# A change to a kernel

A Trainium2 kernel in Tile. Each change is traced through the code before it is run; then its result is given, and at the end why.

## The inputs

The reference program's inputs, by name, type and shape:

~~~text
L0_attn_x: float32 [2, 1024, 128]
L0_attn_Wq: float32 [128, 128]
L0_attn_Wk: float32 [128, 128]
L0_attn_Wv: float32 [128, 128]
L0_attn_Wo: float32 [128, 128]
L0_attn_W_down_kv: float32 [128, 32]
L0_attn_W_up_k: float32 [32, 128]
L0_attn_W_up_v: float32 [32, 128]
L0_ffn_router_w: float32 [160, 128]
L0_ffn_expert_bias: float32 [160]
L0_ffn_w_gate: float32 [160, 64, 128]
L0_ffn_w_down: float32 [160, 128, 64]
L0_ffn_w_gate_shared: float32 [64, 128]
L0_ffn_w_down_shared: float32 [128, 64]
L1_attn_M_init: float32 [128, 128]
L1_attn_eta_w: float32 [128]
L1_attn_eta_b: float32 [1]
L1_attn_alpha_w: float32 [128]
L1_attn_alpha_b: float32 [1]
L1_attn_gate_w: float32 [128]
L1_attn_gate_b: float32 [1]
L1_attn_vg_w1: float32 [128, 128]
L1_attn_vg_w2: float32 [128, 128]
L1_ffn_gate_w: float32 [8, 128]
L1_ffn_w13_weight: float32 [8, 512, 128]
L1_ffn_w2_weight: float32 [8, 128, 256]
~~~

## The kernel

This version passes the check below. Parts that the changes do not touch are left out, as marked.

~~~python
from contextlib import ExitStack
import concourse.bass as bass
import concourse.tile as tile
from concourse import mybir
from concourse.masks import make_identity
from concourse._compat import with_exitstack
F32 = mybir.dt.float32
I32 = mybir.dt.int32
BF16 = mybir.dt.bfloat16
AF = mybir.ActivationFunctionType
ALU = mybir.AluOpType
AX = mybir.AxisListType
PSUM = bass.MemoryType.PSUM
P = 128
B, S = 2, 1024
T = B * S
NT = T // P
NB = T // 512
NH, HD, DL = 16, 8, 32
NG = NH // 4
KT = S // P
CLAMP = 10000.0
DECAY = 0.01 * 0.01
SCALE = 1.0 / (128.0**0.5 + 1e-08)
NE, INTER0 = 160, 64
ROUTED_SCALE = 2.5
SENT = 8
SOME = 96
MORE = 128
PAGES = NE + MORE
FAR = -3.0e38
ONE = 32 * P * PAGES
ROUND = 1.5 * 2.0**23
CH = 64
NCH = S // CH
NE1, INTER1 = 8, 256
EPS = 1e-05
LIMIT = 2000.0
def attention_general(tc, small, xnT, wq_sb, wk_sb, wv_sb, wdn_sb, wuk_sb, wuv_sb, wo_sb,
                      ident, x_sb, ln_stats):
    nc = tc.nc
    with tc.tile_pool(name="gaw", bufs=1) as aw, tc.tile_pool(name="ga2", bufs=2) as a2, \
            tc.tile_pool(name="gps_s", bufs=2, space=PSUM) as ps_s, \
            tc.tile_pool(name="gps_t", bufs=2, space=PSUM) as ps_t, \
            tc.tile_pool(name="gps_o", bufs=1, space=PSUM) as ps_o, \
            tc.tile_pool(name="gps_m", bufs=1, space=PSUM) as ps_m:
        NF = 2 * S - P
        dec = aw.tile([P, NF], F32, tag="dec", name="dec")
        nc.gpsimd.iota(dec, pattern=[[-1, NF]], base=S - P, channel_multiplier=1,
                       allow_small_or_imprecise_dtypes=True)
        nc.scalar.activation(dec, dec, AF.Abs)
        nc.scalar.activation(dec, dec, AF.Exp, scale=-DECAY)
        for b in range(B):
            qT = aw.tile([P, NG, S], F32, tag="qT", name=f"qT_{b}")
            kT = aw.tile([P, NG, S], F32, tag="kT", name=f"kT_{b}")
            vv = aw.tile([P, KT, NG * P], F32, tag="vv", name=f"vv_{b}")
            for blk in range(2):
                cols = slice(b * S + blk * 512, b * S + (blk + 1) * 512)
                own = slice(blk * 512, (blk + 1) * 512)
                for g in range(NG):
                    pq = ps_t.tile([P, 512], F32, tag="t", name="pq")
                    nc.tensor.matmul(pq, wq_sb[:, g, :], xnT[:, cols], start=True, stop=True)
                    nc.scalar.mul(qT[:, g, own], pq, SCALE)
                pkv = ps_m.tile([P, 512], F32, tag="m", name="pkv")
                nc.tensor.matmul(pkv, wk_sb, xnT[:, cols], start=True, stop=False)
                nc.tensor.matmul(pkv, wv_sb, xnT[:, cols], start=False, stop=True)
                kvT = a2.tile([P, 512], F32, tag="kvT", name="kvT")
                nc.vector.tensor_copy(kvT, pkv)
                pl = ps_m.tile([DL, 512], F32, tag="m", name="pl")
                nc.tensor.matmul(pl, wdn_sb, kvT, start=True, stop=True)
                latT = a2.tile([DL, 512], F32, tag="latT", name="latT")
                nc.vector.tensor_copy(latT, pl)
                for g in range(NG):
                    pk = ps_t.tile([P, 512], F32, tag="t", name="pk")
                    nc.tensor.matmul(pk, wuk_sb[:, g, :], latT, start=True, stop=True)
                    nc.vector.tensor_copy(kT[:, g, own], pk)
                for i in range(4):
                    pv = ps_t.tile([P, 512], F32, tag="t", name="pv")
                    nc.tensor.matmul(pv, latT[:, i * P : (i + 1) * P], wuv_sb, start=True, stop=True)
                    nc.scalar.copy(vv[:, 4 * blk + i, :], pv)
            def scores(qt, h, rs):
                g, j = divmod(h, 4)
                rows = slice(32 * j, 32 * j + 32)
                sc = ps_s.tile([P, S], F32, tag="s", name="sc")
# ... lines 85 to 88 left out
                e = a2.tile([P, S], F32, tag="e", name="e", bufs=3)
                nc.vector.tensor_scalar(e, sc, -CLAMP, CLAMP, ALU.max, ALU.min)
                m = small.tile([P, 1], F32, tag="m", name="m")
# ... lines 92 to 94 left out
                nm = small.tile([P, 1], F32, tag="nm", name="nm")
# ... lines 96 to 98 left out
            def turned(e):
                et = a2.tile([P, KT, P], F32, tag="et", name="et", bufs=5)
                for c in range(2):
                    pt = ps_t.tile([P, 4, P], F32, tag="t", name="pt_e")
                    for i in range(4):
                        kt = 4 * c + i
                        nc.tensor.transpose(pt[:, i, :], e[:, kt * P : (kt + 1) * P], ident)
                    nc.scalar.copy(et[:, 4 * c : 4 * c + 4, :], pt)
                return et
            def values(g, o_ps, ets):
                for kt in range(KT):
                    for j in range(4):
                        c = (4 * g + j) * 32
                        nc.tensor.matmul(o_ps[32 * j : 32 * j + 32, g, :], vv[:, kt, c : c + 32],
                                         ets[j][:, kt, :], start=(kt == 0), stop=(kt == KT - 1))
            def projected(qt, o_ps, rs):
                t = b * KT + qt
                ri = small.tile([P, NH], F32, tag="ri", name="ri")
                nc.vector.reciprocal(ri, rs)
                rb = a2.tile([P, NH, 32], F32, tag="rb", name="rb", bufs=1)
                nc.gpsimd.tensor_copy(rb, ri.unsqueeze(2).to_broadcast([P, NH, 32]))
                pr = ps_m.tile([P, NG, P], F32, tag="m", name="pr")
                for g in range(NG):
                    nc.tensor.transpose(pr[:, g, :], rb[:, 4 * g : 4 * g + 4, :], ident)
                r_sb = a2.tile([P, NG, P], F32, tag="r_sb", name="r_sb", bufs=1)
                nc.scalar.copy(r_sb, pr)
                oT = a2.tile([P, NG, P], F32, tag="oT", name="oT")
                nc.vector.tensor_mul(oT, o_ps, r_sb)
                po = ps_m.tile([P, P], F32, tag="m", name="po")
                for g in range(NG):
                    nc.tensor.matmul(po, oT[:, g, :], wo_sb[:, g, :],
                                     start=(g == 0), stop=(g == NG - 1))
                nc.vector.tensor_add(x_sb[:, t, :], x_sb[:, t, :], po)
                ln_stats(t)
# ... lines 133 to 135 left out
            for n in range(len(todo) + 1):
                if n < len(todo):
                    qt, h = todo[n]
                    if h == 0:
                        state[qt] = (ps_o.tile([P, NG, P], F32, tag="o", name="o_ps"),
                                     small.tile([P, NH], F32, tag="rs", name="rs"), [])
# ... lines 142 to 150 left out
def attention_bounded(tc, small, xnT, wq_sb, wkc, wvc, wo_sb, ident, x_sb, ln_stats,
                      up, dn, oh8, eps_t, route0, scattered):
    nc = tc.nc
    with tc.tile_pool(name="bw", bufs=1) as bw, tc.tile_pool(name="bk", bufs=1) as bk, \
            tc.tile_pool(name="bv", bufs=2) as bv, tc.tile_pool(name="bq", bufs=3) as bq, \
            tc.tile_pool(name="be", bufs=4) as be, tc.tile_pool(name="bo", bufs=2) as bo, \
            tc.tile_pool(name="ps_a", bufs=2, space=PSUM) as ps_a, \
            tc.tile_pool(name="ps_b", bufs=4, space=PSUM) as ps_b, tc.manual_schedule():
        def btile(shape, name):
            return bw.tile(shape, F32, tag=name, name=name)
# ... lines 161 to 165 left out
        vvs = [bv.tile([P, KT, NH + 1, 16], F32, tag="vv", name=f"vv{b}") for b in range(B)]
# ... lines 167 to 172 left out
        def pair(name):
            return ps_a.tile([P, 2, 512], F32, tag="a", name=name)
        def keys(b, g):
            kl[b, g] = bk.tile([P, S], F32, tag=f"kl{g}", name=f"kl{b}{g}")
            ku[b, g] = bk.tile([P, S], F32, tag=f"ku{g}", name=f"ku{b}{g}")
# ... lines 178 to 186 left out
            else:
                for blk in range(2):
                    own = slice(blk * 512, (blk + 1) * 512)
                    raw = bq.tile([P, 512], F32, tag="raw", name="kraw", bufs=2)
# ... lines 191 to 193 left out
        def values(b):
            pv = pair("pv")
            for i in range(KT):
                t = b * KT + i
                nc.tensor.matmul(pv[:, i // 4, (i % 4) * P : (i % 4 + 1) * P],
                                 xnT[:, t * P : (t + 1) * P], wvc, start=True, stop=True)
            for h in range(2):
                nc.scalar.copy(vvs[b][:, 4 * h : 4 * h + 4, 0:NH, 0:HD],
                               pv[:, h, :].rearrange("p (a h d) -> p a h d", a=4, d=HD))
        def second():
            own = x_sb[:, KT:NT, :]
            x1 = be.tile([P, KT, P], F32, tag="e", name="x1")
            nm, r, sq = [bq.tile([P, KT], F32, tag=f"s{n}", name=f"s{n}", bufs=1)
# ... lines 207 to 222 left out
            for blk in range(2):
                pt = ps_b.tile([P, 512], F32, tag="b", name="pt")
# ... lines 225 to 231 left out
        def queries(u):
            b, qb, g = units[u]
            own = slice(qb * 512, (qb + 1) * 512)
            pq = ps_b.tile([P, 512], F32, tag="b", name="pq")
            nc.tensor.matmul(pq, wq_sb[:, g, :], xnT[:, b * S + qb * 512 : b * S + (qb + 1) * 512],
                             start=True, stop=True)
            ql[u] = bq.tile([P, 512], F32, tag="ql", name="ql")
            qu[u] = bq.tile([P, 512], F32, tag="qu", name="qu")
            mp[u] = bq.tile([P, 4, 4, 2], F32, tag="mp", name="mp")
# ... lines 241 to 243 left out
            else:
                raw = bq.tile([P, 512], F32, tag="raw", name="qraw", bufs=2)
# ... lines 246 to 248 left out
        def shift(u):
            pm = ps_b.tile([P, 512], F32, tag="b", name="pm")
            for i in range(4):
                nc.tensor.transpose(pm[:, i * P : (i + 1) * P],
                                    pad[:, i, :, :].rearrange("p a b -> p (a b)"), ident)
            ms = bq.tile([P, 512], F32, tag="raw", name="ms", bufs=2)
            nc.scalar.copy(ms, pm)
            nc.gpsimd.tensor_add(qu[u], qu[u], ms)
            nc.gpsimd.tensor_add(ql[u], ql[u], ms)
        def largest(u, i, half):
# ... lines 259 to 262 left out
            if u == 0 and half:
                sa = [ps_b.tile([P, 512], F32, tag="b", name="sf") for _ in range(2)]
# ... lines 265 to 274 left out
            def after():
                if u == 0 and half:
                    for j in range(2):
                        nc.vector.tensor_reduce(mp[u][:, qt, 2 * half + j : 2 * half + j + 1, kb],
                                                sa[j], AX.X, ALU.max)
                else:
                    nc.vector.tensor_reduce(mp[u][:, qt, 2 * half : 2 * half + 2, kb], pa,
                                            AX.X, ALU.max)
            return todo, after
        def tile_of(u, k):
            return (4 * units[u][1] + k - FIRST) % KT
        FIRST = 4
        def rows_of(half, j):
            return slice(64 * half + 32 * j, 64 * half + 32 * j + 32)
        def other(u):
# ... lines 290 to 299 left out
            eo[u] = be.tile([P, 4, 512], F32, tag="eo", name="eo", bufs=1)
            for half in range(2):
                nc.scalar.activation(eo[u][:, 2 * half : 2 * half + 2, :], ps[half], AF.Exp)
        def exps(u, k, half):
            b, qb, g = units[u]
            kt = tile_of(u, k)
            if half == 1:
                es[u, k] = be.tile([P, 4, 512], F32, tag="e", name="e")
            e = es[u, k]
            ps = [ps_b.tile([P, 512], F32, tag="b", name="sb") for _ in range(2)]
# ... lines 310 to 317 left out
            def after():
                for j in range(2):
                    nc.scalar.activation(e[:, 2 * half + j, :], ps[j], AF.Exp)
            return todo, after
        def whole(u, k):
            cols = slice((k - FIRST) * P, (k - FIRST + 1) * P)
            nc.vector.copy_predicated(es[u, k][:, :, cols],
                                      upp.bitcast(I32).unsqueeze(1).to_broadcast([P, 4, P]),
                                      eo[u][:, :, cols])
        def both(*work):
            work = [w for w in work if w]
            for n in range(0, max((len(w[0]) for w in work), default=0), 2):
                for w in work:
                    for out, lhs, rhs in w[0][n : n + 2]:
                        nc.tensor.matmul(out, lhs, rhs, start=True, stop=True)
            for w in work:
                w[1]()
        def product(u, k):
# ... lines 336 to 338 left out
            o_ps = ps_b.tile([P, 512], F32, tag="b", name="o_ps")
# ... lines 340 to 344 left out
            if k == 1:
                od[u] = bo.tile([P, 512], F32, tag="od", name="od")
                nc.scalar.copy(od[u], o_ps)
            elif k == 2:
                os[u] = bo.tile([P, 512], F32, tag="o", name="o")
# ... lines 350 to 352 left out
            else:
                part = bo.tile([P, 512], F32, tag="part", name="part", bufs=1)
# ... lines 355 to 358 left out
        def sums(u):
            ps = ps_b.tile([P, 512], F32, tag="b", name="ps_r")[:, 0:16]
            for i in range(4):
                nc.tensor.matmul(ps[:, 4 * i : 4 * i + 4], os[u][:, i * P : (i + 1) * P],
                                 ident[:, HD::32], start=True, stop=True)
            ri = bo.tile([P, 16], F32, tag="ri", name="ri")
            nc.vector.reciprocal(ri, ps)
            ris[u] = bo.tile([P, 16, 32], F32, tag="rb", name="rb", bufs=1)
            nc.gpsimd.tensor_copy(ris[u], ri.unsqueeze(2).to_broadcast([P, 16, 32]))
        def divided(u):
            b, qb, g = units[u]
            pd = ps_b.tile([P, 512], F32, tag="b", name="pd")
            for i in range(4):
                nc.tensor.transpose(pd[:, i * P : (i + 1) * P],
                                    ris[u][:, 4 * i : 4 * i + 4, :].rearrange("p a b -> p (a b)"),
                                    ident)
            oT[g] = os[u]
            if g < NG - 1:
                oT[g] = bo.tile([P, 512], F32, tag=f"oT{g}", name=f"oT{g}", bufs=1)
            nc.vector.tensor_mul(oT[g], os[u], pd)
        def projected(u, po):
            b, qb, g = units[u]
            for i in range(4):
                for k in range(NG):
                    nc.tensor.matmul(po[:, i * P : (i + 1) * P], oT[k][:, i * P : (i + 1) * P],
                                     wo_sb[:, k, :], start=(k == 0), stop=(k == NG - 1))
            t = b * KT + 4 * qb
            nc.vector.tensor_add(x_sb[:, t : t + 4, :], x_sb[:, t : t + 4, :],
                                 po.rearrange("p (a b) -> p a b", a=4))
            for i in range(4):
                ln_stats(t + i)
        LEAD, N, U = 11, 9, len(units)
        when = [1, 2, 3, 4, 5, 6, 7, 8, 9, 10, 11, 12, 13, 14, 15, 16]
        routes = [route0(i, lambda name: ps_b.tile([P, 512], F32, tag="b", name=name))
                  for i in range(NB - 1)]
        sent = [scattered(i, 0, 32 if i < NB - 2 else SENT) for i in range(NB - 1)]
# ... lines 395 to 398 left out
        for s in range(-LEAD, end + 4):
# ... lines 400 to 432 left out
            for blk in range(NB - 1):
                o = s - (N * (4 * blk + 5) + 2)
                for _ in range(when.count(o)):
                    next(routes[blk])
            blk = (s - (N * 5 + 2 + when[-1] + 1)) // (4 * N)
            if 0 <= blk < NB and s < end:
                for g in sent[: blk + 1]:
                    if next(g, sent) is not sent:
                        break
        sums(U - 1)
        divided(U - 1)
        projected(U - 1, pair("po")[:, 0, :])
@with_exitstack
def model(ctx, tc, x, wq, wk, wv, wo, wdown, wupk, wupv, rw, ebias, wg, wd, wgs, wds,
          m0, etaalpha, eta_b, alpha_b, gw, gate_b, vg1, vg2, gw1, w13, w2, out):
    nc = tc.nc
    const = ctx.enter_context(tc.tile_pool(name="const", bufs=1))
    def cst(shape, name):
        return const.tile(shape, F32, tag=name, name=name)
    def load(ap, shape, name):
        w = cst(shape, name)
        nc.sync.dma_start(w, ap)
        return w
# ... lines 456 to 467 left out
    small = ctx.enter_context(tc.tile_pool(name="small", bufs=4))
    def ln_stats(t):
        st = small.tile([P, 6], F32, tag="st", name=f"st_{t}")
        nc.vector.bn_stats(st, x_sb[:, t, :])
        nc.vector.bn_aggr(mv[:, t, :], st)
    def ln_block(psum, xnT, blk, xn_of):
        pt = psum.tile([P, 4, P], F32, tag="m", name="pt")
        for i in range(4):
            t = 4 * blk + i
            xn = xn_of(t)
            nc.vector.tensor_scalar(xn, x_sb[:, t, :], mv[:, t, 0:1], rstd[:, t : t + 1],
                                    ALU.subtract, ALU.mult)
            nc.tensor.transpose(pt[:, i, :], xn, ident)
        nc.scalar.copy(xnT[:, blk * 512 : (blk + 1) * 512], pt.rearrange("p a b -> p (a b)"))
    fd = ctx.enter_context(tc.tile_pool(name="fd", bufs=1, space=bass.MemoryType.DRAM))
    xs = fd.tile([P * PAGES, P], F32, tag="xs", name="xs")
    ys = fd.tile([P * PAGES, P], F32, tag="ys", name="ys")
    wt = fd.tile([P * NE, P], F32, tag="wt", name="wt")
    l0w = ExitStack()
    rt = l0w.enter_context(tc.tile_pool(name="rt", bufs=1))
    def rtile(shape, name, dtype=F32):
        return rt.tile(shape, dtype, tag=name, name=name)
# ... lines 490 to 504 left out
    nc.gpsimd.iota(page, pattern=[[0, 1]], base=NE, channel_multiplier=1,
                   allow_small_or_imprecise_dtypes=True)
# ... lines 507 to 511 left out
    nc.gpsimd.iota(cur, pattern=[[1, NE]], base=1, channel_multiplier=0,
                   allow_small_or_imprecise_dtypes=True)
# ... lines 514 to 544 left out
        for _ in range(3):
# ... lines 546 to 630 left out
    def scattered(i, first, end):
        for n in range(first, end):
            j, k = divmod(n, 8)
            nc.gpsimd.memset(between, 0.0)
            s = nc.gpsimd.indirect_dma_start(
                xs, bass.IndirectOffsetOnAxis(ap=idx[:, 4 * i + j, k : k + 1], axis=0),
                xn_[i][:, j, :], None).ins
            tc.declare_no_dep(s, group="rows", reason="no row is given out twice")
            tc.add_to_no_dep_group("rows", s)
            scatters.append(s)
            yield
    with tc.tile_pool(name="aw", bufs=1) as aw:
        def aload(ap, shape, name):
            w = aw.tile(shape, F32, tag=name, name=name)
            nc.sync.dma_start(w, ap)
            return w
# ... lines 647 to 660 left out
        gw_sb = load(gw, [P, 1], "gw_sb")
        ebc = load(eta_b.partition_broadcast(P), [P, 1], "ebc")
        abc = load(alpha_b.partition_broadcast(P), [P, 1], "abc")
        gbc = load(gate_b.partition_broadcast(P), [P, 1], "gbc")
# ... lines 665 to 667 left out
        gw1_sb = load(gw1, [P, NE1], "gw1_sb")
        zeros = cst([P, P], "zeros")
        nc.gpsimd.memset(zeros, 0.0)
        xsr = xs.rearrange("(r n) d -> r n d", n=PAGES)
        for i in range(0, PAGES, 18):
            nc.sync.dma_start(xsr[:, i : i + 18, :], zeros.unsqueeze(1).to_broadcast([P, 18, P]))
        ysr = ys.rearrange("(r n) d -> r n d", n=PAGES)
        for i in range(NE + SOME, PAGES, 16):
            nc.sync.dma_start(ysr[:, i : i + 16, :], zeros.unsqueeze(1).to_broadcast([P, 16, P]))
        wtr = wt.rearrange("(e p) c -> p e c", p=P)
        wgr = wg.rearrange("p (e c) -> p e c", c=INTER0)
        wdr = wd.rearrange("(e p) d -> p e d", p=INTER0)
        for i in range(0, NE, 40):
            own = slice(i, i + 40)
            nc.sync.dma_start(wtr[:, own, 0:INTER0], wgr[:, own, :])
            for h in range(2):
                half = slice(64 * h, 64 * h + 64)
                nc.sync.dma_start(wtr[half, own, INTER0:P], wdr[:, own, half])
        xnT = aw.tile([P, T], F32, tag="xnT", name="xnT")
        wkc = aw.tile([P, NG, P], F32, tag="wkc", name="wkc")
        wvc = aw.tile([P, P], F32, tag="wvc", name="wvc")
        up = aw.tile([P, S], F32, tag="up", name="up")
        dn = aw.tile([P, S], F32, tag="dn", name="dn")
        oh8 = aw.tile([P, 1], F32, tag="oh8", name="oh8")
        with tc.tile_pool(name="a0", bufs=2) as a0, \
                tc.tile_pool(name="ps_0", bufs=2, space=PSUM) as ps_0, tc.manual_schedule():
            def once(shape, name, dtype=F32):
                return a0.tile(shape, dtype, tag=name, name=name, bufs=1)
# ... lines 696 to 708 left out
            pw = ps_0.tile([P, P], F32, tag="m", name="pw")
# ... lines 710 to 713 left out
            pw1 = ps_0.tile([DL, P], F32, tag="m", name="pw1")
# ... lines 715 to 717 left out
            def xn_of(t):
                return a0.tile([P, P], F32, tag="xn", name=f"xn_{t}", bufs=4)
            pwk = ps_0.tile([P, NG * P], F32, tag="w", name="pwk")
            nc.tensor.matmul(pwk, w1T, wuk_sb.rearrange("p a b -> p (a b)"), start=True, stop=True)
            pwv = ps_0.tile([P, P], F32, tag="w", name="pwv")
# ... lines 723 to 731 left out
            nc.scalar.activation(sqw[1], pwk, AF.Square)
# ... lines 733 to 736 left out
            pn = ps_0.tile([P, 2 * NH], F32, tag="m", name="pn_w")
# ... lines 738 to 747 left out
            fl = aw.tile([1, 1], I32, tag="fl", name="fl")
# ... lines 749 to 756 left out
        with cond.Else():
            with tc.tile_pool(name="a1", bufs=2) as a1, \
                    tc.tile_pool(name="ps_1", bufs=2, space=PSUM) as ps_1:
# ... lines 760 to 763 left out
                for blk in (2, 3):
                    ln_block(ps_1, xnT, blk,
                             lambda t: a1.tile([P, P], F32, tag="xn", name=f"xn_{t}"))
            attention_general(tc, small, xnT, wq_sb, wk_sb, wv_sb, wdn_sb, wuk_sb, wuv_sb, wo_sb,
                              ident, x_sb, ln_stats)
            with tc.tile_pool(name="ps_r", bufs=4, space=PSUM) as ps_r:
                for i in range(NB - 1):
                    for _ in route0(i, lambda name: ps_r.tile([P, 512], F32, tag="r", name=name)):
# ... lines 772 to 774 left out
    with tc.tile_pool(name="fw", bufs=1) as fw, tc.tile_pool(name="fs", bufs=3) as fs, \
            tc.tile_pool(name="ps_g", bufs=4, space=PSUM) as ps_g, \
            tc.tile_pool(name="ps_o", bufs=1, space=PSUM) as ps_o, \
            tc.tile_pool(name="ps_s", bufs=3, space=PSUM) as ps_s:
        def ftile(shape, name):
            return fw.tile(shape, F32, tag=name, name=name)
        def side(shape, name):
            return ps_s.tile(shape, F32, tag="s", name=name)
        cD1 = fd.tile([KT, NE1 * B * P], F32, tag="cD1", name="cD1")
        l0b = ExitStack()
        l0p = l0b.enter_context(tc.tile_pool(name="l0p", bufs=1))
        wg_sb = l0p.tile([P, NE * INTER0], F32, tag="wg_sb", name="wg_sb")
        nq = NE * INTER0 // 4
        wdr = wd.rearrange("(n p) d -> p n d", p=P)
        wd_sb = l0p.tile([P, NE // 2, P], F32, tag="wd_sb", name="wd_sb")
        for i in range(4):
            nc.sync.dma_start(wg_sb[:, i * nq : (i + 1) * nq], wg[:, i * nq : (i + 1) * nq])
            nc.sync.dma_start(wd_sb[:, 20 * i : 20 * i + 20, :], wdr[:, 20 * i : 20 * i + 20, :])
        prow = ftile([P, 1], "prow")
        nc.gpsimd.iota(prow, pattern=[[0, 1]], base=0, channel_multiplier=1,
                       allow_small_or_imprecise_dtypes=True)
        w8 = ftile([P, NT, 8], "w8")
        last_of = []
        for a, shape in ((xn_, [P, 4, P]), (pr_, [P, 4, NE]), (key_, [P, 4, NE]), (m8_, [P, 4, 8]),
                         (m8s_, [P, 4, 8])):
            a.append(ftile(shape, f"last{len(last_of)}"))
            last_of.append(a)
        def shared(i):
            t0 = 4 * i
            pt = side([P, 4, P], "pt")
            for j in range(4):
                nc.tensor.transpose(pt[:, j, :], xn_[i][:, j, :], ident)
            xT = fs.tile([P, 512], F32, tag="xsh", name="xsh", bufs=3)
            nc.vector.tensor_copy(xT, pt.rearrange("p a b -> p (a b)"))
            yield
            g_ps = ps_g.tile([INTER0, 512], F32, tag="g", name="gs_ps")
            nc.tensor.matmul(g_ps, wgs_sb, xT, start=True, stop=True)
            hh = fs.tile([INTER0, 512], F32, tag="hsh", name="hsh", bufs=1)
            nc.scalar.activation(hh, g_ps, AF.Silu)
            po = side([P, 4, P], "po_s")
            for j in range(4):
                nc.tensor.matmul(po[:, j, :], hh[:, j * P : (j + 1) * P], wds_sb,
                                 start=True, stop=True)
            nc.vector.tensor_add(x_sb[:, t0 : t0 + 4, :], x_sb[:, t0 : t0 + 4, :], po)
            yield
        widx = fw.tile([P, MORE], U32, tag="widx", name="widx")
        count = fw.tile([1, 1], mybir.dt.int32, tag="count", name="count")
        def further():
            e1 = fs.tile([P, 1], F32, tag="e1", name="e1")
            left = fs.tile([P, NB], F32, tag="left", name="left")
            nc.vector.scalar_tensor_tensor(left, ec, NE - 0.5, ec, ALU.is_lt, ALU.mult,
                                           accum_out=e1)
            eb = fs.tile([P, P], F32, tag="eb", name="eb", bufs=1)
            nc.vector.tensor_copy(eb, e1.to_broadcast([P, P]))
            pe = side([P, P], "pe_r")
            nc.tensor.matmul(pe, eb, ident, start=True, stop=True)
            nc.vector.tensor_scalar(widx, pe, float(P), prow, ALU.mult, ALU.add)
            nc.vector.tensor_scalar(count, given[0:1, :], -float(NE), None, ALU.add)
        def weights():
            for i in range(NB):
                key, pr, m8, m8s = key_[i], pr_[i], m8_[i], m8s_[i]
                sm = fs.tile([P, 4], F32, tag="sm", name="sm")
                nc.vector.reciprocal(m8, m8)
                nc.vector.tensor_reduce(sm, m8, AX.X, ALU.add, negate=True)
                nc.vector.tensor_scalar(sm, sm, 1e-09, None, ALU.add)
                nc.vector.reciprocal(sm, sm)
                junk = fs.tile([P, NE], F32, tag="junk", name="junk", bufs=1)
                for j in range(4):
                    own = w8[:, 4 * i + j, :]
                    for k in range(8):
                        nc.vector.scalar_tensor_tensor(junk, key[:, j, :], m8s[:, j, k : k + 1],
                                                       pr[:, j, :], ALU.is_equal, ALU.mult,
                                                       accum_out=own[:, k : k + 1])
                        yield
                    nc.vector.reciprocal(own, own)
                    nc.vector.tensor_scalar(own, own, sm[:, j : j + 1], -ROUTED_SCALE,
                                            ALU.mult, ALU.mult)
        xsr = xs.rearrange("(r n) d -> r n d", n=PAGES)
        GP = 8
        xg, hg, wx_g = {}, {}, {}
        def fetched(n):
            xp = p3.tile([P, GP, P], F32, tag="xp", name="xp")
            ld = nc.sync.dma_start(xp, xsr[:, n * GP : (n + 1) * GP, :]).ins
            for s in scatters:
                tc.add_manual_dep(ld, s.name, mybir.DependencyInfo(mybir.DependencyClass.Sync,
                                                                   mybir.DependencyReason.DATA),
                                  reason="rows of the page")
            xg[n] = xp
            if n * GP >= NE:
                wx = p3.tile([P, GP, P], F32, tag="wx", name="wx")
                for q in range(GP):
                    c = n * GP + q - NE
                    nc.gpsimd.indirect_dma_start(
                        wx[:, q, :], None, wt,
                        bass.IndirectOffsetOnAxis(ap=widx[:, c : c + 1], axis=0))
                wx_g[n] = wx
        def turned(n):
            xp = xg[n]
            xT = p2.tile([P, GP, P], F32, tag="xT", name="xT")
            for h in range(2):
                pt = side([P, 4, P], "pt_x")
                for q in range(4):
                    nc.tensor.transpose(pt[:, q, :], xp[:, 4 * h + q, :], ident)
                if h:
                    nc.vector.tensor_copy(xT[:, 4:8, :], pt)
                else:
                    nc.scalar.copy(xT[:, 0:4, :], pt)
            xg[n] = xT
        def opened(n):
            xT = xg.pop(n)
            if n in wx_g:
                hg[n] = p2.tile([P, GP, P], F32, tag="hx", name="hx")
                g_ps = ps_g.tile([P, GP // 2, P], F32, tag="g", name="gx_ps")
# ... lines 888 to 897 left out
            g_ps = ps_g.tile([P, GP // 2, P], F32, tag="g", name="g_ps")
# ... lines 899 to 904 left out
            hg[n] = p2.tile([P, GP // 2, P], F32, tag="hg", name="hg")
            nc.scalar.activation(hg[n], g_ps, AF.Silu)
        def closed(n):
            h = hg.pop(n)
            y = p2.tile([P, GP, P], F32, tag="y", name="y")
            y_ps = [ps_g.tile([P, 512], F32, tag="g", name="y_ps") for _ in range(2)]
# ... lines 911 to 928 left out
            nc.vector.tensor_copy(parts_[1][2], parts_[1][0])
            nc.sync.dma_start(ysr[:, n * GP : (n + 1) * GP, :], y)
        def pages(groups, beside):
            for n in range(-2, len(groups) + 2):
                for ahead, step in ((2, fetched), (0, turned), (-1, opened), (-2, closed)):
                    if 0 <= n + ahead < len(groups):
                        step(groups[n + ahead])
                for _ in range(4):
                    next(beside, None)
        hm = ftile([P, 2], "hm")
        nc.gpsimd.memset(hm, 0.0)
        for c in range(2):
            nc.gpsimd.memset(hm[64 * c : 64 * c + 64, c : c + 1], 1.0 / CH)
        hmb = ftile([P, 2, P], "hmb")
        nc.gpsimd.tensor_copy(hmb, hm.unsqueeze(2).to_broadcast([P, 2, P]))
        h1 = ftile([P, 2], "h1")
        nc.gpsimd.tensor_scalar(h1, hm, float(CH), None, ALU.mult)
        kws = []
        for n in range(2):
            kws.append(ftile([P, B, 4], f"kw{n}"))
            nc.gpsimd.tensor_copy(kws[n][:, :, 2:4], h1.unsqueeze(1).to_broadcast([P, B, 2]))
        gwb = ftile([P, P], "gwb")
        nc.gpsimd.tensor_copy(gwb, gw_sb.to_broadcast([P, P]))
        half_b = ftile([P, 3], "half_b")
        for n, a in enumerate((ebc, abc, gbc)):
            nc.gpsimd.tensor_scalar(half_b[:, n : n + 1], a, 0.5, None, ALU.mult)
        tops = []
        for n in range(2):
            tops.append(ftile([P, B, 8], f"top{n}"))
            nc.gpsimd.memset(tops[n], -FAR)
        idle = ftile([1, 1], "idle")
        outr = out.rearrange("(n p) d -> p n d", p=P)
        def of_pair(a, p):
            return a.rearrange("p (b k) c -> p b k c", b=B)[:, :, p, :]
        def roots(p):
            rt = fs.tile([P, 2, B], F32, tag="rt", name="rt")
            nc.scalar.activation(rt[:, 0, :], of_pair(mv, p)[:, :, 1], AF.Sqrt, bias=eps_t)
            nc.scalar.activation(rt[:, 1, :], of_pair(mv, p)[:, :, 1], AF.Sqrt, scale=float(P))
            return rt
        def normal(p, rt, name):
            r = fs.tile([P, B], F32, tag="rp", name="rp")
            nc.vector.reciprocal(r, rt[:, 0, :])
            nm = fs.tile([P, B], F32, tag="nmr", name="nmr")
            nc.vector.scalar_tensor_tensor(nm, of_pair(mv, p)[:, :, 0], -1.0, r, ALU.mult, ALU.mult)
            xn = f2.tile([P, B, P], F32, tag=name, name=name)
            for b in range(B):
                nc.scalar.activation(xn[:, b, :], x_sb[:, b * KT + p, :], AF.Identity,
                                     scale=r[:, b : b + 1], bias=nm[:, b : b + 1])
            return xn, r
        def turned_pair(xn, name):
            pt = side([P, B, P], "pt")
            for b in range(B):
                nc.tensor.transpose(pt[:, b, :], xn[:, b, :], ident)
            xT = f2.tile([P, B, P], F32, tag=name, name=name, bufs=3)
            nc.scalar.copy(xT, pt)
            return xT
        ready, made, x1T, x2T, xcs = {}, {}, {}, {}, {}
        def prepared(p):
# ... lines 987 to 991 left out
            kn = fs.tile([P, B], F32, tag="kn", name="kn")
# ... lines 993 to 1002 left out
            sg = fs.tile([P, B, 2], F32, tag="sg", name="sg")
# ... lines 1004 to 1009 left out
            km = fs.tile([P, B, 2], F32, tag="km", name="km")
            nc.vector.tensor_copy(km, pk[:, :, 0:2])
            dm = fs.tile([P, B, 2], F32, tag="dm", name="dm")
# ... lines 1013 to 1017 left out
            gate = fs.tile([P, B, 2], F32, tag="gate", name="gate")
# ... lines 1019 to 1024 left out
            am = fs.tile([P, B, 2], F32, tag="am", name="am")
            bk = fs.tile([P, B, 2], F32, tag="bk", name="bk")
# ... lines 1027 to 1033 left out
        def memory(p):
            xnT = x1T.pop(p)
            outT = f2.tile([P, B, P], F32, tag="outT", name="outT")
            siT = f2.tile([P, B, P], F32, tag="siT", name="siT")
            made[p] = outT, siT
            for c in range(2):
# ... lines 1040 to 1048 left out
                hs = fs.tile([P, B], F32, tag="hs", name="hs")
# ... lines 1050 to 1057 left out
                for b in range(B):
                    kept.append(f2.tile([P, P], F32, tag=f"kp{b}", name="kp"))
# ... lines 1060 to 1066 left out
                ss = fs.tile([P, B], F32, tag="ss", name="ss")
                news = []
                for b in range(B):
                    new = f2.tile([P, P], F32, tag=f"new{b}", name="new")
                    nc.vector.scalar_tensor_tensor(new, pe[:, b, :], bk[:, b, c : c + 1], kept[b],
                                                   ALU.mult, ALU.add)
                    sq = f2.tile([P, P], F32, tag="sq", name="sq_n")
# ... lines 1074 to 1078 left out
                nr = fs.tile([P, B], F32, tag="nr", name="nr")
# ... lines 1080 to 1086 left out
        def finished(p):
# ... lines 1088 to 1107 left out
            l8 = fs.tile([P, B, NE1], F32, tag="l8", name="l8")
            chosen = fs.tile([P, B, NE1], F32, tag="chosen", name="chosen")
            both = fs.tile([P, B], F32, tag="both", name="both")
# ... lines 1111 to 1113 left out
            pr = fs.tile([P, B, NE1], F32, tag="pr1", name="pr_g")
# ... lines 1115 to 1126 left out
            cT = f2.tile([NE1, B * P], F32, tag="cT2", name="cT2")
            nc.scalar.mul(cT, pc.rearrange("p a b -> p (a b)"), 0.5)
            nc.sync.dma_start(cD1[p].rearrange("(e t) -> e t", e=NE1), cT)
            cs = f2.tile([P, NE1, B * P], F32, tag="cb1", name="cb1")
# ... lines 1131 to 1133 left out
        def experts1(p):
            cs, xT = xcs.pop(p), x2T.pop(p).rearrange("p a b -> p (a b)")
            o_ps = ps_o.tile([P, 512], F32, tag="o", name="og_ps")[:, : B * P]
            xc, hw = {}, {}
            def weighted(e):
                xc[e] = f3.tile([P, B * P], F32, tag="xc", name="xc")
                nc.vector.tensor_mul(xc[e], xT, cs[:, e, :])
            def product(ps, e, part, rhs):
                for h in range(2):
                    at = (4 * e + 2 * part + h) * P
                    nc.tensor.matmul(ps[:, h, :], w13_sb[:, at : at + P], rhs, start=True, stop=True)
            def closed(e):
                for h in range(2):
                    nc.tensor.matmul(o_ps, w2_sb[:, 2 * e + h, :], hw[e][:, h, :],
                                     start=(e == h == 0), stop=(e == NE1 - 1 and h == 1))
            weighted(0)
            weighted(1)
            for e in range(NE1):
                g_ps = ps_g.tile([P, 2, B * P], F32, tag="g", name="gg_ps")
                product(g_ps, e, 0, xT)
                hh = f3.tile([P, 2, B * P], F32, tag="hh", name="hh_g")
                nc.scalar.activation(hh, g_ps, AF.Silu)
                yield
                u_ps = ps_g.tile([P, 2, B * P], F32, tag="g", name="u_ps")
# ... lines 1158 to 1160 left out
                hw[e] = f3.tile([P, 2, B * P], F32, tag="hw", name="hw_g")
# ... lines 1162 to 1166 left out
            o_sb = f2.tile([P, B, P], F32, tag="o_sb", name="o_sb")
# ... lines 1168 to 1177 left out
        def gathered():
            late = []
            def add(t, k, gt):
                nc.vector.scalar_tensor_tensor(x_sb[:, t, :], gt, w8[:, t, k : k + 1],
                                               x_sb[:, t, :], ALU.mult, ALU.add)
                if k == 7:
                    ln_stats(t)
            for p in range(KT):
                for t in (p, KT + p):
                    for k in range(8):
                        gt = f3.tile([P, P], F32, tag="gt", name="gt", bufs=24)
# ... lines 1189 to 1197 left out
        def steps(g, n=1):
            for _ in range(n):
                next(g, None)
        w = weights()
        with tc.manual_schedule():
            last = route0(NB - 1, lambda name: ps_g.tile([P, 512], F32, tag="g", name=name))
            behind = scattered(NB - 2, SENT, 32)
            beside = [shared(i) for i in range(NB)]
            steps(last)
            steps(behind, 32)
            steps(beside[0])
            steps(last, 3)
            steps(last, 2)
            steps(last, 2)
            steps(beside[1])
            steps(last, 2)
            for _ in last:
                pass
            for _ in scattered(NB - 1, 0, 32):
                pass
            further()
            for i in range(NB):
                for _ in beside[i]:
                    steps(w, 9)
                steps(w, 9)
        some = (NE + SOME) // GP
        more = nc.values_load(count[0:1, 0:1], min_val=0, max_val=MORE,
                              skip_runtime_bounds_check_because="full pages of 8 T rows")
        with tc.tile_pool(name="p2", bufs=2) as p2, tc.tile_pool(name="p3", bufs=3) as p3:
            with tc.manual_schedule():
                first, own = list(range(NE // GP, some)), list(range(NE // GP))
                mixed, own = own[:2], own[2:]
                for n in range(len(first)):
                    mixed += first[n : n + 1] + own[: 1 + n % 2]
                    own = own[1 + n % 2 :]
                pages(mixed, w)
                for _ in w:
                    pass
            with tc.If(more > SOME):
                pages(list(range(some, PAGES // GP)), iter(()))
        l0b.close()
        layer1 = ExitStack()
        f1 = layer1.enter_context(tc.tile_pool(name="f1", bufs=1))
        f2 = layer1.enter_context(tc.tile_pool(name="f2", bufs=2))
        f3 = layer1.enter_context(tc.tile_pool(name="f3", bufs=3))
        w13_sb = f1.tile([P, NE1 * 2 * INTER1], F32, tag="w13_sb", name="w13_sb")
        w2_sb = f1.tile([P, NE1 * 2, P], F32, tag="w2_sb", name="w2_sb")
# ... lines 1245 to 1314 left out
    def heads(w):
        n = w.shape[0]
        padded = np.zeros((n, NH, 32), w.dtype)
        padded[:, :, :HD] = w.reshape(n, NH, HD)
        return padded.reshape(n, NG, P)
# ... lines 1320 to 1347 left out
def kernel(**inputs):
# ... lines 1349 to 1353 left out
    for name, a in _laid_out(np, {k: np.asarray(v) for k, v in inputs.items()}).items():
        a = np.ascontiguousarray(a)
        arrays[f"in_{name}"] = a
        args.append(nc.dram_tensor(f"in_{name}", a.shape, mybir.dt.from_np(a.dtype),
                                   kind="ExternalInput").ap())
    args.append(nc.dram_tensor("out_x", (T, P), F32, kind="ExternalOutput").ap())
# ... lines 1360 to 1364 left out
~~~

## The check

Each version is built for the chip and then run in the instruction-level simulator with its race detector on. The run must end, and the outputs must be finite and agree with the reference within bounds. A version can fail by a data race, a semaphore race, a deadlock, NaN or inf, wrong values, a read of memory that it has not written, or a refusal by the build. The simulator fills memory that was never written with NaN and refuses most reads of bytes that still belong to an earlier tile. Tile gives a tile its slot at its first write; tiles of one tag take their slots in the order in which the code first writes them, while other ready work may be reordered; a deadlock over slots is found when the kernel is built.

## Change 1, to the kernel above

~~~diff
--- before.py
+++ after.py
@@ -24,8 +24,8 @@
 SCALE = 1.0 / (128.0**0.5 + 1e-08)
 NE, INTER0 = 160, 64
 ROUTED_SCALE = 2.5
-SENT = 8
-SOME = 96
+SENT = 12
+SOME = 88
 MORE = 128
 PAGES = NE + MORE
 FAR = -3.0e38
@@ -441,6 +441,9 @@
                         break
         sums(U - 1)
         divided(U - 1)
+        for g in sent:
+            for _ in g:
+                pass
         projected(U - 1, pair("po")[:, 0, :])
 @with_exitstack
 def model(ctx, tc, x, wq, wk, wv, wo, wdown, wupk, wupv, rw, ebias, wg, wd, wgs, wds,
@@ -672,8 +675,8 @@
         for i in range(0, PAGES, 18):
             nc.sync.dma_start(xsr[:, i : i + 18, :], zeros.unsqueeze(1).to_broadcast([P, 18, P]))
         ysr = ys.rearrange("(r n) d -> r n d", n=PAGES)
-        for i in range(NE + SOME, PAGES, 16):
-            nc.sync.dma_start(ysr[:, i : i + 16, :], zeros.unsqueeze(1).to_broadcast([P, 16, P]))
+        for i in range(NE + SOME, PAGES, 8):
+            nc.sync.dma_start(ysr[:, i : i + 8, :], zeros.unsqueeze(1).to_broadcast([P, 8, P]))
         wtr = wt.rearrange("(e p) c -> p e c", p=P)
         wgr = wg.rearrange("p (e c) -> p e c", c=INTER0)
         wdr = wd.rearrange("(e p) d -> p e d", p=INTER0)
@@ -729,6 +732,30 @@
             sqw = [once([P, NG * P], f"sqw{i}") for i in range(2)]
             wf = wq_sb.rearrange("p a b -> p (a b)")
             nc.gpsimd.tensor_mul(sqw[0], wf, wf)
+            prow = rtile([P, 1], "prow")
+            nc.gpsimd.iota(prow, pattern=[[0, 1]], base=0, channel_multiplier=1,
+                           allow_small_or_imprecise_dtypes=True)
+            hm = rtile([P, 2], "hm")
+            nc.gpsimd.memset(hm, 0.0)
+            for c in range(2):
+                nc.gpsimd.memset(hm[64 * c : 64 * c + 64, c : c + 1], 1.0 / CH)
+            hmb = rtile([P, 2, P], "hmb")
+            nc.gpsimd.tensor_copy(hmb, hm.unsqueeze(2).to_broadcast([P, 2, P]))
+            h1 = rtile([P, 2], "h1")
+            nc.gpsimd.tensor_scalar(h1, hm, float(CH), None, ALU.mult)
+            kws = []
+            for n in range(2):
+                kws.append(rtile([P, B, 4], f"kw{n}"))
+                nc.gpsimd.tensor_copy(kws[n][:, :, 2:4], h1.unsqueeze(1).to_broadcast([P, B, 2]))
+            gwb = rtile([P, P], "gwb")
+            nc.gpsimd.tensor_copy(gwb, gw_sb.to_broadcast([P, P]))
+            half_b = rtile([P, 3], "half_b")
+            for n, a in enumerate((ebc, abc, gbc)):
+                nc.gpsimd.tensor_scalar(half_b[:, n : n + 1], a, 0.5, None, ALU.mult)
+            tops = []
+            for n in range(2):
+                tops.append(rtile([P, B, 8], f"top{n}"))
+                nc.gpsimd.memset(tops[n], -FAR)
             nc.scalar.activation(sqw[1], pwk, AF.Square)
             ln_block(ps_0, xnT, 1, xn_of)
             for i in range(2):
@@ -787,29 +814,25 @@
         nq = NE * INTER0 // 4
         wdr = wd.rearrange("(n p) d -> p n d", p=P)
         wd_sb = l0p.tile([P, NE // 2, P], F32, tag="wd_sb", name="wd_sb")
-        for i in range(4):
-            nc.sync.dma_start(wg_sb[:, i * nq : (i + 1) * nq], wg[:, i * nq : (i + 1) * nq])
-            nc.sync.dma_start(wd_sb[:, 20 * i : 20 * i + 20, :], wdr[:, 20 * i : 20 * i + 20, :])
-        prow = ftile([P, 1], "prow")
-        nc.gpsimd.iota(prow, pattern=[[0, 1]], base=0, channel_multiplier=1,
-                       allow_small_or_imprecise_dtypes=True)
         w8 = ftile([P, NT, 8], "w8")
         last_of = []
         for a, shape in ((xn_, [P, 4, P]), (pr_, [P, 4, NE]), (key_, [P, 4, NE]), (m8_, [P, 4, 8]),
                          (m8s_, [P, 4, 8])):
             a.append(ftile(shape, f"last{len(last_of)}"))
             last_of.append(a)
+        sh_ = ExitStack()
+        sh = sh_.enter_context(tc.tile_pool(name="sh", bufs=1))
         def shared(i):
             t0 = 4 * i
             pt = side([P, 4, P], "pt")
             for j in range(4):
                 nc.tensor.transpose(pt[:, j, :], xn_[i][:, j, :], ident)
-            xT = fs.tile([P, 512], F32, tag="xsh", name="xsh", bufs=3)
+            xT = sh.tile([P, 512], F32, tag="xsh", name="xsh", bufs=3)
             nc.vector.tensor_copy(xT, pt.rearrange("p a b -> p (a b)"))
             yield
             g_ps = ps_g.tile([INTER0, 512], F32, tag="g", name="gs_ps")
             nc.tensor.matmul(g_ps, wgs_sb, xT, start=True, stop=True)
-            hh = fs.tile([INTER0, 512], F32, tag="hsh", name="hsh", bufs=1)
+            hh = sh.tile([INTER0, 512], F32, tag="hsh", name="hsh", bufs=1)
             nc.scalar.activation(hh, g_ps, AF.Silu)
             po = side([P, 4, P], "po_s")
             for j in range(4):
@@ -818,7 +841,8 @@
             nc.vector.tensor_add(x_sb[:, t0 : t0 + 4, :], x_sb[:, t0 : t0 + 4, :], po)
             yield
         widx = fw.tile([P, MORE], U32, tag="widx", name="widx")
-        count = fw.tile([1, 1], mybir.dt.int32, tag="count", name="count")
+        count = fw.tile([1, 1], I32, tag="count", name="count")
+        erow = fw.tile([1, MORE], I32, tag="erow", name="erow")
         def further():
             e1 = fs.tile([P, 1], F32, tag="e1", name="e1")
             left = fs.tile([P, NB], F32, tag="left", name="left")
@@ -828,6 +852,7 @@
             nc.vector.tensor_copy(eb, e1.to_broadcast([P, P]))
             pe = side([P, P], "pe_r")
             nc.tensor.matmul(pe, eb, ident, start=True, stop=True)
+            nc.vector.tensor_scalar(erow, pe[0:1, :], float(P), None, ALU.mult)
             nc.vector.tensor_scalar(widx, pe, float(P), prow, ALU.mult, ALU.add)
             nc.vector.tensor_scalar(count, given[0:1, :], -float(NE), None, ALU.add)
         def weights():
@@ -860,14 +885,22 @@
                                                                    mybir.DependencyReason.DATA),
                                   reason="rows of the page")
             xg[n] = xp
-            if n * GP >= NE:
-                wx = p3.tile([P, GP, P], F32, tag="wx", name="wx")
+            if n * GP >= NE and n not in wx_g:
+                wx = p3.tile([P, GP, P], F32, tag="wx", name="wx", bufs=2)
                 for q in range(GP):
                     c = n * GP + q - NE
                     nc.gpsimd.indirect_dma_start(
                         wx[:, q, :], None, wt,
                         bass.IndirectOffsetOnAxis(ap=widx[:, c : c + 1], axis=0))
                 wx_g[n] = wx
+        def by_sp(groups):
+            for n in groups:
+                wx_g[n] = l0p.tile([P, GP, P], F32, tag="wx_s", name="wx_s", bufs=3)
+                for q in range(GP):
+                    c = n * GP + q - NE
+                    at = nc.sync.value_load(erow[0:1, c : c + 1], min_val=0, max_val=(NE - 1) * P)
+                    nc.sync.dma_start(wx_g[n][:, q, :], wt[bass.ds(at, P), :])
+                    yield
         def turned(n):
             xp = xg[n]
             xT = p2.tile([P, GP, P], F32, tag="xT", name="xT")
@@ -928,34 +961,15 @@
             nc.scalar.copy(parts_[0][2], parts_[0][0])
             nc.vector.tensor_copy(parts_[1][2], parts_[1][0])
             nc.sync.dma_start(ysr[:, n * GP : (n + 1) * GP, :], y)
-        def pages(groups, beside):
+        def pages(groups, beside, loads):
             for n in range(-2, len(groups) + 2):
                 for ahead, step in ((2, fetched), (0, turned), (-1, opened), (-2, closed)):
                     if 0 <= n + ahead < len(groups):
                         step(groups[n + ahead])
                 for _ in range(4):
                     next(beside, None)
-        hm = ftile([P, 2], "hm")
-        nc.gpsimd.memset(hm, 0.0)
-        for c in range(2):
-            nc.gpsimd.memset(hm[64 * c : 64 * c + 64, c : c + 1], 1.0 / CH)
-        hmb = ftile([P, 2, P], "hmb")
-        nc.gpsimd.tensor_copy(hmb, hm.unsqueeze(2).to_broadcast([P, 2, P]))
-        h1 = ftile([P, 2], "h1")
-        nc.gpsimd.tensor_scalar(h1, hm, float(CH), None, ALU.mult)
-        kws = []
-        for n in range(2):
-            kws.append(ftile([P, B, 4], f"kw{n}"))
-            nc.gpsimd.tensor_copy(kws[n][:, :, 2:4], h1.unsqueeze(1).to_broadcast([P, B, 2]))
-        gwb = ftile([P, P], "gwb")
-        nc.gpsimd.tensor_copy(gwb, gw_sb.to_broadcast([P, P]))
-        half_b = ftile([P, 3], "half_b")
-        for n, a in enumerate((ebc, abc, gbc)):
-            nc.gpsimd.tensor_scalar(half_b[:, n : n + 1], a, 0.5, None, ALU.mult)
-        tops = []
-        for n in range(2):
-            tops.append(ftile([P, B, 8], f"top{n}"))
-            nc.gpsimd.memset(tops[n], -FAR)
+                for _ in range(2):
+                    next(loads, None)
         idle = ftile([1, 1], "idle")
         outr = out.rearrange("(n p) d -> p n d", p=P)
         def of_pair(a, p):
@@ -1204,6 +1218,10 @@
             behind = scattered(NB - 2, SENT, 32)
             beside = [shared(i) for i in range(NB)]
             steps(last)
+            nc.vector.memset(wg_sb[0:1, 0:1], 0.0)
+            for i in range(4):
+                nc.sync.dma_start(wg_sb[:, i * nq : (i + 1) * nq], wg[:, i * nq : (i + 1) * nq])
+                nc.sync.dma_start(wd_sb[:, 20 * i : 20 * i + 20, :], wdr[:, 20 * i : 20 * i + 20, :])
             steps(behind, 32)
             steps(beside[0])
             steps(last, 3)
@@ -1216,10 +1234,13 @@
             for _ in scattered(NB - 1, 0, 32):
                 pass
             further()
+            loads = by_sp(range(NE // GP, (NE + SOME) // GP - 1, 2))
+            steps(loads, 24)
             for i in range(NB):
                 for _ in beside[i]:
                     steps(w, 9)
                 steps(w, 9)
+        sh_.close()
         some = (NE + SOME) // GP
         more = nc.values_load(count[0:1, 0:1], min_val=0, max_val=MORE,
                               skip_runtime_bounds_check_because="full pages of 8 T rows")
@@ -1230,11 +1251,11 @@
                 for n in range(len(first)):
                     mixed += first[n : n + 1] + own[: 1 + n % 2]
                     own = own[1 + n % 2 :]
-                pages(mixed, w)
+                pages(mixed + own, w, loads)
                 for _ in w:
                     pass
             with tc.If(more > SOME):
-                pages(list(range(some, PAGES // GP)), iter(()))
+                pages(list(range(some, PAGES // GP)), iter(()), iter(()))
         l0b.close()
         layer1 = ExitStack()
         f1 = layer1.enter_context(tc.tile_pool(name="f1", bufs=1))
~~~

### Trace

1. Hunks in order.
- Constants: `SENT` 8 to 12, `SOME` 96 to 88.
- `attention_bounded`: a drain of every generator in `sent`, before the last `projected`.
- `ysr` zeroing: step and width 16 to 8.
- Setup: `prow`, `hm`, `hmb`, `h1`, `kws`, `gwb`, `half_b`, `tops` move from `fw` to `rt`.
- `wg_sb`/`wd_sb` loads move after `steps(last)`, behind a vector memset of one element of `wg_sb`.
- Tags `xsh`, `hsh` move from `fs` to a new pool `sh`, closed before `some`.
- New `erow` [1,128] I32, written in `further` from `pe[0:1, :]`.
- `fetched`: skips the indirect loads of groups already in `wx_g`; tag `wx` has bufs=2.
- New `by_sp`: tag `wx_s`, bufs=3, SP value loads and SP DMAs from `wt`.
- `pages` takes `loads` and advances it twice per trip; callers pass `mixed + own, w, loads`, or empty iterators in the `If`.

2. Are all scatters still issued once? NB = 2048/512 = 4, so `sent` covers blocks 0 and 1 with 0..31 and block 2 with 0..11. `behind = scattered(NB - 2, SENT, 32)` covers 12..31, which is 20 steps, and `steps(behind, 32)` exhausts it. The drain `for g in sent: for _ in g: pass` issues what the loop left. Routes of block 2 run at o = s - 119 in 1..16, so s = 120..135, and its scatters start at s = 45+2+17+72 = 136. The drain comes after the loop, so the indices are written first. The general branch's call lies in lines left out (772 to 774). Closed for the printed path.

3. Do the page counts agree? NE/GP = 20, some = 248/8 = 31, PAGES/GP = 36. The zeroing runs 248, 256, 264, 272, 280 with width 8, which ends exactly at 288. `first` = 20..30 is 11 groups. After `own[:2]`, 18 own groups remain. Trips n = 0..10 take 1,2,1,2,1,2,1,2,1,2,1 = 16, so 2 remain, and `mixed + own` adds groups 18 and 19. All 31 groups are handled.

4. Who writes the moved constants? `gw_sb`, `ebc`, `abc`, `gbc` are loaded before the `a0` pool. `rtile` allocates from `rt`, and Python names persist in `model`, so `further` and the layer 1 code see the same names. The close of `l0w` is not among the printed lines, so whether `rt` lives until the last use cannot be read here. The operations are the same GpSimd operations on SBUF, and no PSUM operand appears.

5. Is `erow` legal and right? `pe` is `eb` transposed by the identity matmul, so `pe[0, j]` = e1[j]. A VectorE read from PSUM into SBUF I32, one PSUM tensor input, is allowed by the Trainium skill's PSUM access table. MORE = 128 matches the width of `pe`. The expert number is at most 159, because `ec` entries of NE - 0.5 or more are zeroed, if at most one block marks a page. Then 159*128 = 20352 equals `max_val=(NE - 1) * P`, and a slice of P rows ends at 20480 = P*NE, inside `wt`.

6. Moved weights: `nc.vector.memset(wg_sb[0:1, 0:1], 0.0)` precedes the first DMA over the same bytes, and Tile orders that overlap. Every byte of `wg_sb` is then loaded by four quarters and `wd_sb` by 4*20 = 80 blocks, before `pages`. Closed.

7. Space in the phase of `p2` and `p3`: `wx_s` adds 3*8*128*4 = 12 KiB. `fs` gives up 3*2 + 2 = 8 KiB to `sh`, which closes before those pools open, and `wx` gives up one 4 KiB slot. Net growth is about `erow`. The full total cannot be formed. The close of `sh` before `l0b` keeps the stack nested.

8. Does `wx` with bufs=2 stall? In the list the odd groups stand at 4, 9, 14, 19, 24, and group 30 at 27. A group is fetched at n = position - 2 and opened at n = position + 1, so only about one or two are alive. In the `If`, groups 31..35 are consecutive. The third GpSimd load waits for `opened` of the first, which needs its own `wx` and an SP page load. Nothing of that first group stands behind the waiting GpSimd load. No cycle there.

9. When is each `wx_s` slot taken? `by_sp(range(20, 30, 2))` gives groups 20, 22, 24, 26, 28, eight loads each. `steps(loads, 24)` performs loads 1..24, which fills groups 20, 22, 24, and therefore all three slots. Load 25 creates group 26's tile and must take group 20's slot. That load is the first `next(loads, None)` of `pages`, at trip n = -2.

10. When is group 20's slot free? The list is 0, 1, 20, 2, 21, 3, 4, 22, ..., so group 20 stands at position 2. `fetched(20)` is at trip n = 0, `turned(20)` at n = 2, `opened(20)` at n = 3. `opened` is partly left out, but it branches on `if n in wx_g`, and the weights in that tile have no other printed consumer. So group 20's tile is held until the reads at n = 3.

11. Does the SP queue let that happen? In code order SP has at n = -2: the xp load of group 0, load 25, load 26. At n = -1 come group 1's xp load and loads 27, 28. At n = 0 comes `ld = nc.sync.dma_start(xp, ...)` for group 20. The calls stand under `with tc.manual_schedule()`, which by its name keeps the written order. Load 25 waits for the slot of group 20. The release waits for `opened(20)`, which uses `xT = xg.pop(n)`, made by `turned(20)` from `xp`. That `xp` is loaded by an SP DMA standing behind load 25 on the same queue. Each link needs the next, and the last one needs the first: a cycle.

12. Could something break the cycle? The guard `n not in wx_g` concerns only the indirect loads. A wait for a DMA sits on the issuing sequencer, as the Trainium skill's DMA page says, so SP stops at load 25. Reordering of ready work could place group 20's xp load ahead of load 25, but the block is manually scheduled. A fourth slot does not exist, since `bufs=3`.

13. Is `wx_g[26]` at least registered in time? Load 25 sets it at n = -2, before `fetched(26)` at n = 15, and group 28 is set at load 33, n = 2, before n = 20. So there is no double fetch; the dictionary is right and only the slot timing is wrong.

14. Weighing: scatters, page counts, moved weights and `erow` close on printed lines; the life of `rt` and the whole space total stay unseen. The slot cycle over `wx_s` rests on the counts 24, 3 slots, and trips -2 and 3. It holds for any data, because the build lays out all trips. The forecast is a deadlock over slots, expected to be found when the kernel is built. The remaining doubt is whether the manual schedule may move a ready SP load forward.

Verdict before the run: it deadlocks (chance of passing: 14 in 100).

### Result

The version deadlocked.

~~~text
DeadlockException: Deadlock detected!
Tile wx_16952 (needed by I-16955, InstDMACopy from kernel.py::892) is waiting for a slot of tag 'wx' (without tag= or offset=, a tile's tag is its name) of pool 'p3' (bufs=2); all of that tag's slots are held by wx_16349, wx_16701.
Tile wx_s_16201 (needed by I-16211, InstDMACopy from kernel.py::902) is waiting for a slot of tag 'wx_s' (without tag= or offset=, a tile's tag is its name) of pool 'l0p' (bufs=3); all of that tag's slots are held by wx_s_15751, wx_s_15832, wx_s_15913.
If the tiles on a line above must be live at the same time, raise bufs= for their tag or give some of them another tag.
  line 1381, in kernel: with tile.TileContext(nc) as tc:
~~~

## Trying a fix

Steps 9 to 11 found it: `wx_s_16201` is group 26's tile, needed by I-16211 (line 902, load 25), and the three holders are groups 20, 22, 24. The `wx_16952` line follows from it: group 25 waits for `opened(21)`, whose page load stands behind the stalled SP.

~~~diff
--- before.py
+++ after.py
@@ -969,5 +969,5 @@
                 for _ in range(4):
                     next(beside, None)
-                for _ in range(2):
+                for _ in range(2 if n > 3 else 0):
                     next(loads, None)
         idle = ftile([1, 1], "idle")
~~~

Load 25 now follows `opened(20)` of trip 3, and load 33 ends trip 8, just after `opened(22)`. Both slots are released by earlier code. Load 40 falls in trip 11, before `fetched(26)` at 15 and `fetched(28)` at 20, so no group is fetched twice. The `wx` pair then frees in order. Risks the first fault may have hidden are the life of `rt` and the registers of 40 value loads. Passing is more likely than not. Chance of passing: 77 in 100.

The patched version passed the check.

The pass confirms that moving loads 25 to 40 later, load 25 from trip -2 to trip 4, removes the cycle; the patched version was not run on a chip. The patch cures the fault and keeps all 40 loads on SP. It gives up no start of load 25 that three slots allowed, since load 25 had to wait for group 20's slot in any case. "Both slots are released by earlier code" is likely false for group 22: load 33 comes in trip 8, and `closed(22)`, a likely reader in left-out lines, in trip 9. Nothing printed that it needs stands behind load 33.

## Why change 1 failed

The rule, from the code and the message: an in-order queue must not reach a write to a tile whose slot is released only through later work on that same queue. Before the change, the loads of `wx` stood on the GpSimd queue and SP carried the page loads, so a wait for a weight slot could not hold back the `xp` load that frees it.

On a chip. The build stops while the instructions are being ordered, so no program exists and nothing reaches a chip.

The trace in hindsight. The forecast was right, and by the real cause; steps 9 to 11 decided it. One detail is likely false: step 10 ends the hold at n = 3, but `wt` also carries `wd` in columns `INTER0:P`, so `closed(20)` at n = 4 likely reads the tile too; the cycle is the same.

Step 10 rested on left-out lines of `opened`, and step 11 took `manual_schedule` "by its name"; the result supports that reading. Step 8's finding on `wx` holds for an unblocked SP queue. The life of `rt`, left open in step 4, was not settled by the build stop; the patched version leaves it as it was and passes.

To carry over. When prefetch loads are added to a queue that also carries the loads their consumers need, count how many tiles are written before the first release, and check that the first load of each tile past `bufs` is written after everything on that queue that the release of its slot depends on.
